# A change to a kernel

A Trainium2 kernel in raw Bass. Each change is traced through the code before it is run; then its result is given, and at the end why.

## The inputs

The reference program's inputs, by name, type and shape:

~~~text
x: float32 [3125, 256]
src: int32 [50000]
dst: int32 [50000]
L0_gnn_weight: float32 [256, 256]
L0_gnn_attn_l: float32 [4, 64]
L0_gnn_attn_r: float32 [4, 64]
L0_ffn_attention_mask: float32 [8, 1, 1, 128]
L0_ffn_wr: float32 [256, 1]
L0_ffn_br: float32 [1]
L0_ffn_w1: float32 [256, 1024]
L0_ffn_b1: float32 [1024]
L0_ffn_w2: float32 [1024, 256]
L0_ffn_b2: float32 [256]
L1_gnn_W: float32 [256, 256]
L1_gnn_b: float32 [256]
L1_ffn_W_fx: float32 [256, 512]
L1_ffn_b_fx: float32 [512]
L1_ffn_W_x: float32 [256, 512]
L1_ffn_b_x: float32 [512]
L1_ffn_W_slice: float32 [64, 64]
L1_ffn_b_slice: float32 [64]
L1_ffn_W_q: float32 [64, 64]
L1_ffn_W_k: float32 [64, 64]
L1_ffn_W_v: float32 [64, 64]
L1_ffn_W_out: float32 [512, 256]
L1_ffn_b_out: float32 [256]
L1_ffn_temperature: float32 [1, 8, 1, 1]
L2_gnn_W: float32 [256, 256]
L2_gnn_b: float32 [256]
L2_ffn_router_w: float32 [8, 256]
L2_ffn_w1: float32 [8, 256, 256]
L2_ffn_b1: float32 [8, 256]
L2_ffn_w2: float32 [8, 256, 256]
L2_ffn_b2: float32 [8, 256]
L3_gnn_W: float32 [256, 8, 32]
L3_gnn_att_src: float32 [8, 32]
L3_gnn_att_dst: float32 [8, 32]
L3_gnn_bias: float32 [256]
L3_ffn_Wr: float32 [256, 8]
L3_ffn_br: float32 [8]
L3_ffn_W1: float32 [8, 256, 512]
L3_ffn_b1: float32 [8, 512]
L3_ffn_W2: float32 [8, 512, 256]
L3_ffn_b2: float32 [8, 256]
L3_ffn_gamma: float32 [256]
L3_ffn_beta: float32 [256]
~~~

## The kernel

This version passes the check below. Parts that the changes do not touch are left out, as marked.

~~~python
import concourse.bass as bass
from concourse import mybir
from contextlib import ExitStack
F32 = mybir.dt.float32
I32 = mybir.dt.int32
BF16 = mybir.dt.bfloat16
ALU = mybir.AluOpType
ACT = mybir.ActivationFunctionType
AX = mybir.AxisListType
ds = bass.ds
P = 128
D = 256
# ... lines 13 to 15 left out
NT = (N_NODES + P - 1) // P
REST = N_NODES - (NT - 1) * P
CH = 5
NC = NT // CH
# ... lines 20 to 31 stand in the diff
S_GROUPS = SLOTS // GRP
LN_EPS = 1e-5
KSEL = 1561
CAP3 = float(-(-N_NODES * 5 // 4 // 8))
ORDER = ("g0", "f0", "g1", "t1", "g2", "m2", "g3", "f3", "n3")
GNNS = ("g0", "g1", "g2", "g3")
BIG_NUM = 3.0e38
AHEAD = 5
def tiles_before(st):
    return NT * ORDER.index(st)
def groups_at(q):
    return (T_GROUPS - q + TG - 1) // TG
def rows_before(st):
    return NT * GNNS.index(st)
class Chain:
    def __init__(self, sem):
        self.sem, self.done, self.turn = sem, 0, 0
    def mark(self, ins):
        ins.then_inc(self.sem, 1)
        self.done += 1
    def sync(self, eng):
        eng.wait_ge(self.sem, self.turn + self.done)
    def step(self, eng, ins):
        self.mark(ins)
        self.sync(eng)
# ... lines 57 to 61 left out
def build(nc, a, out):
    ctx = ExitStack()
    with ctx:
        def sb(name, shape, dt=F32):
            return ctx.enter_context(nc.sbuf_tensor(name, shape, dt))
        sems = {}
        def sem(name):
            if name not in sems:
                sems[name] = ctx.enter_context(nc.semaphore(name))
            return sems[name]
        X = sb("X", [P, NT * D])
        ACC = sb("ACC", [P, NT * ROW])
        BIG = sb("BIG", [P, 12800])
        XS = sb("XS", [P, CH * D])
        XT = sb("XT", [P, KB * CW])
        WA = sb("WA", [P, 4096])
        WB = sb("WB", [P, 4096])
        WG = sb("WG", [P, KB * 272])
        SW = sb("SW", [P, CH * 512])
# ... lines 81 to 87 stand in the diff
        ONES = sb("ONES", [P, P])
        IOTA = sb("IOTA", [P, P])
# ... lines 90 to 102 left out
        DINV = sb("DINV", [P, NT])
        DEG = sb("DEG", [P, NT])
        SMALL = sb("SMALL", [P, 6 * 200])
        IDN = sb("IDN", [P, 2 * NT], I32)
        SLI = sb("SLI", [P, 4], I32)
        SLF = sb("SLF", [P, 16])
        TMP = sb("TMP", [P, 2 * ROW])
        COEF = sb("COEF", [P, NT])
        CSTB = sb("CSTB", [P, 13 * D])
# ... lines 112 to 120 stand in the diff
        RANKROW = BIG[:, 5120:5120 + NT * P]
        JUNK = BIG[:, 5120 + NT * P:5120 + 2 * NT * P]
        HT = BIG[:, 0:8 * CW]
        dst2 = SW[:, 0:ET].bitcast(I32)
        dlo = SW[:, ET:2 * ET].bitcast(I32)
        dhi = SW[:, 2 * ET:3 * ET].bitcast(I32)
        dlob = SW[:, 3 * ET:3 * ET + ET // 2].bitcast(BF16)
        dhib = SW[:, 4 * ET:4 * ET + ET // 2].bitcast(BF16)
        HB = 7
        H_TURNS = ET // (2 * HB)
        H_EARLY = 8
        ob = OH[:, 0:HB * P].bitcast(BF16)
# ... lines 133 to 138 left out
        def tile(buf, t, w=D, stride=D):
            return buf[:, ds(t * stride, w)]
# ... lines 141 to 166 left out
        line = Chain(sem("dve_line"))
# ... lines 168 to 181 left out
        def _(sp):
# ... lines 183 to 191 left out
            sp.dma_start(tile_src[0:ET - 3 * P, 3 * P:4 * P], a["src"][3 * P * P:ET * P].rearrange("(p e) -> p e", e=P)).then_inc(sem("ld_tsrc"), 16)
# ... lines 193 to 196 left out
            def store_table(st):
                for c in range(NC):
                    sp.wait_ge(sem("rows"), rows_before(st) + AHEAD + (c + 1) * CH)
                    sp.dma_start(table[c * CW:(c + 1) * CW, :].rearrange("(t p) c -> p t c", p=P),
# ... lines 201 to 206 stand in the diff
                sp.dma_start(B1[:, 0:8], a["L0_ffn_b1"].rearrange("(b p) -> p b", p=P)).then_inc(sem("ld_f0"), 16)
            sp.dma_start(CSTB[:, 2 * D:3 * D], a["L0_ffn_b2"].partition_broadcast(P)).then_inc(sem("ld_f0"), 16)
            sp.dma_start(CSTB[:, 3 * D:4 * D], a["L0_ffn_wr"].rearrange("a b -> (a b)").partition_broadcast(P)).then_inc(sem("ld_f0"), 16)
            sp.dma_start(SLF[:, 15:16], a["L0_ffn_br"].partition_broadcast(P)).then_inc(sem("ld_f0"), 16)
# ... lines 211 to 213 left out
            sp.dma_start(RANKROW, wtab.rearrange("a b -> (a b)").partition_broadcast(P)).then_inc(sem("f0_rankrow"), 16)
            for n, name in ((4, "L1_gnn_b"), (5, "L2_gnn_b"), (6, "L3_gnn_bias"), (7, "L3_ffn_gamma"), (8, "L3_ffn_beta")):
# ... lines 216 to 222 stand in the diff
            for n, name in enumerate(("W_slice", "W_q", "W_k", "W_v")):
                sp.dma_start(WB[0:64, 64 * n:64 * n + 64], a["L1_ffn_" + name]).then_inc(sem("ld_t1"), 16)
# ... lines 225 to 230 left out
            sp.dma_start(BSL, a["L1_ffn_b_slice"].partition_broadcast(P)).then_inc(sem("ld_t1"), 16)
            sp.wait_ge(sem("t1_mout"), 1)
# ... lines 233 to 239 stand in the diff
            with nc.allow_non_contiguous_dma(reason="bias columns"):
                sp.dma_start(B1[:, :].rearrange("p (e b) -> p e b", e=8), a["L2_ffn_b1"].rearrange("e (b p) -> p e b", p=P)).then_inc(sem("ld_m2"), 16)
            sp.dma_start(ROUTER.rearrange("p (b e) -> p b e", b=KB), a["L2_ffn_router_wT"].rearrange("(b p) e -> p b e", p=P)).then_inc(sem("ld_m2"), 16)
            sp.wait_ge(sem("m2_b2zero"), 1)
            for j in range(CH):
# ... lines 245 to 251 stand in the diff
            sp.dma_start(WR.rearrange("p (b e) -> p b e", b=KB), a["L3_ffn_Wr"].rearrange("(b p) e -> p b e", p=P)).then_inc(sem("ld_wr"), 16)
            sp.dma_start(BR, a["L3_ffn_br"].partition_broadcast(P)).then_inc(sem("ld_wr"), 16)
            sp.wait_ge(sem("f3_chosen"), 1)
            e = [sp.value_load(CHOSEN[0:1, k:k + 1], min_val=0, max_val=7) for k in range(2)]
            one = lambda name, k: a[name][ds(e[k], 1)]
# ... lines 257 to 273 left out
        def _(g):
# ... lines 275 to 279 left out
                            pattern=[[-1, P]], channel_multiplier=1).then_inc(sem("cst"), 1)
            g.affine_select(out=LOWER[:, :], in_=ONES[:, :], compare_op=ALU.is_gt, fill=0.0, base=0,
# ... lines 282 to 292 stand in the diff
                g.indirect_dma_start(out=BIG[:, t * ROW:(t + 1) * ROW], out_offset=None, in_=table,
                                     in_offset=bass.IndirectOffsetOnAxis(ap=IDN[:, t:t + 1], axis=0)).then_inc(sem("g0_gathered"), 16)
                g.indirect_dma_start(out=ACC[:, t * ROW:(t + 1) * ROW], out_offset=None, in_=table,
                                     in_offset=bass.IndirectOffsetOnAxis(ap=IDN[:, NT + t:NT + t + 1], axis=0)).then_inc(sem("g0_gathered"), 16)
            g.wait_ge(sem("slot_tile"), 1)
            for k in range(4):
                g.indirect_dma_start(out=slot_src[:, k * P:(k + 1) * P], out_offset=None, in_=a["src"].rearrange("(t e) -> t e", e=P),
                                     in_offset=bass.IndirectOffsetOnAxis(ap=SLI[:, k:k + 1], axis=0)).then_inc(sem("ld_slots"), 16)
                g.indirect_dma_start(out=slot_dst[:, k * P:(k + 1) * P], out_offset=None, in_=a["dst"].rearrange("(t e) -> t e", e=P),
# ... lines 302 to 324 stand in the diff
            with g.Fori(0, NC) as c:
                for j in range(CH):
# ... lines 327 to 329 left out
                    g.tensor_tensor(WSUM, WSUM, SW[:, j * 512:(j + 1) * 512], ALU.add).then_inc(sem("t1_wsum"), 1)
            gather_tiles("g2", "a2")
            gather_slots("g3", "a3")
            with g.Fori(0, NC) as c:
                g.wait_ge(sem("a3_out"), c + 1)
                acc = ACC[:, ds(c * CH * ROW, CH * ROW)].rearrange("p (t c) -> p t c", c=ROW)[:, :, 0:D]
                g.tensor_tensor(acc, acc, CSTB[:, 6 * D:7 * D].unsqueeze(1).to_broadcast([P, CH, D]), ALU.add).then_inc(sem("a3_biased"), 1)
        @block.tensor
        def _(pe):
            pe.sem_inc(sem("tp"), AHEAD)
            pe.wait_ge(sem("cst"), 6)
            def turn(st, c, j):
# ... lines 342 to 345 left out
                    mm = pe.transpose(PB[j % 2][:, b * P:(b + 1) * P], XS[:, j * D + b * P:j * D + (b + 1) * P], IDENT[:, :])
# ... lines 347 to 352 stand in the diff
                        if at:
                            turn(st, *at)
# ... lines 355 to 360 stand in the diff
                        mm.then_inc(sem(f"{st}_mm"), 1)
                turn(st, 0, 0)
                turn(st, 0, 1)
                chunks(pe, body)
            hist = PB[7][:, 0:NT]
            def count(first, turns):
                with pe.Fori(0, turns) as i:
# ... lines 368 to 374 left out
            pe.sem_inc(sem("h_used"), 2)
# ... lines 376 to 393 left out
            def ffn(st, w1, w2, ready1, ready2):
                pe.sem_inc(sem(f"{st}_hid"), AHEAD)
# ... lines 396 to 426 left out
            def sum_slots(st, width):
                pe.sem_inc(sem(f"{st}_mm"), BODY)
                regs = [pe.alloc_register(f"{st}_tile{k}") for k in range(GRP)]
                def body(i, groups, tiles):
                    for q in range(groups):
                        n0 = (i * TG + q) * GRP
                        if q < tiles:
                            pe.wait_ge(sem(f"tiles_in{q}"), 16 * GRP * (i + 1 + (st == "a2") * groups_at(q)))
# ... lines 435 to 447 stand in the diff
            project("g1", D)
            sum_slots("a1", D)
            def slices(st):
                pe.wait_ge(sem("ld_t1"), 16 * 12)
                pe.wait_ge(sem("a1_acc"), BODY + SLOTS)
# ... lines 453 to 459 left out
                pe.sem_inc(sem(f"{st}_lg"), AHEAD)
                pe.sem_inc(sem(f"{st}_tok"), AHEAD)
# ... lines 462 to 482 left out
                def body(c, more):
                    for j in range(CH):
                        for k, part in ((2, lambda cc, jj: turn(st, cc, jj)), (1, logits)):
                            at = ahead(c, j, k, more)
                            if at:
                                part(*at)
                        tokens(c, j)
# ... lines 490 to 538 left out
            def experts(st):
                pe.sem_inc(sem(f"{st}_hid"), AHEAD)
# ... lines 541 to 586 left out
            def sum_attended(st):
                regs = [pe.alloc_register(f"{st}_win{k}") for k in range(GRP)]
# ... lines 589 to 606 left out
                pe.sem_inc(sem(f"{st}_mm"), BODY)
# ... lines 608 to 611 left out
                def body(i, end):
                    for q in range(NG):
                        g = i * NG + q
                        if q + 1 < end:
                            terms(g + 1, q + 1, (g + 1) * GRP)
                        pe.wait_ge(sem(f"{st}_scaled"), g + 1)
                        for k in range(GRP):
                            if k == 4 and q + 2 < end:
                                turned(g + 2, (q + 2) % NG, False)
                            n = i * BODY + q * GRP + k
                            pe.wait_ge(sem(f"{st}_acc"), BODY + n + 1 - 4)
                            pe.matmul(PB[k % 4][:, 0:ROW], OH4[:, (q * GRP + k) * P:(q * GRP + k + 1) * P],
                                      G[:, (q * GRP + k) * ROW:(q * GRP + k + 1) * ROW], start=True, stop=True).then_inc(sem(f"{st}_mm"), 1)
# ... lines 625 to 650 left out
        def _(act):
            act.sem_inc(sem("xt"), AHEAD)
            def ln_root(st):
                act.wait_ge(sem("var"), ORDER.index(st) + 1)
                act.activation(T1[:, :], VAR[:, :], ACT.Sqrt).then_inc(sem("std"), 1)
            def to_xt(st, c, j):
                act.wait_ge(sem("tp"), tiles_before(st) + AHEAD + c * CH + j + 1)
                act.activation(XT[:, :].rearrange("p (b n) -> p b n", b=KB)[:, :, j * P:(j + 1) * P],
                               PB[j % 2][:, 0:D].rearrange("p (b n) -> p b n", b=KB), ACT.Copy).then_inc(sem("xt"), 1)
            def project(st):
                with act.Fori(0, NC) as c:
# ... lines 662 to 667 stand in the diff
                    act.activation(BIG[:, ds(t * D, D)], ACC[:, ds(t * ROW, D)], ACT.Relu, scale=DINV[:, ds(t, 1)]).then_inc(sem(f"{st}_relu"), 1)
            def ffn(st, func, root=None):
                act.sem_inc(sem(f"{st}_act"), AHEAD)
                def body(c, more, first=False):
                    for h in range(8):
                        act.wait_ge(sem(f"{st}_hid"), AHEAD + c * 8 + h + 1)
                        k = 2 + 2 * (h % 2)
                        for s in range(2):
                            ins = act.activation(HT[:, h * CW + s * HALF:h * CW + (s + 1) * HALF], PB[k + s][:, 0:HALF], func, bias=B1[:, h:h + 1])
                        ins.then_inc(sem(f"{st}_act"), 1)
                        if h == 1 and root and not first:
                            root(c - 1)
                    if more:
                        for j in range(CH):
                            to_xt(st, c + 1, j)
# ... lines 683 to 692 left out
            project("g0")
            act.wait_ge(sem("deg"), 1)
            act.activation(DINV[:, :], VAR[:, :], ACT.Sqrt).then_inc(sem("dinv"), 1)
            act.wait_ge(sem("g0_logit"), 1)
            act.activation(ADS[:, 0:4 * NT], ADS[:, 0:4 * NT], ACT.Exp).then_inc(sem("g0_exp"), 1)
            ln_root("f0")
            act.wait_ge(sem("f0_scoreP"), 1)
# ... lines 700 to 706 stand in the diff
                    act.wait_ge(sem(f"{st}_lg"), AHEAD + c * CH + j + 1 - CH)
                    to_xt(st, c, j)
                def exps(c, j):
                    w = SW[:, j * 512:(j + 1) * 512]
                    act.wait_ge(sem(f"{st}_sub"), c * CH + j + 1)
                    act.activation(w, w, ACT.Exp).then_inc(sem(f"{st}_exp"), 1)
                def body(c, more):
                    for j in range(CH):
                        for k, part in ((2, turned), (1, exps)):
                            at = ahead(c, j, k, more)
                            if at:
                                part(*at)
                        to_swt(st, c * CH + j)
# ... lines 720 to 724 left out
                act.activation(ATT, ATT, ACT.Exp, scale=0.125).then_inc(sem(f"{st}_exp2"), 1)
            def to_swt(st, n):
                act.wait_ge(sem(f"{st}_tok"), AHEAD + n + 1)
                act.activation(SWT.rearrange("p (b n) -> p b n", b=4)[:, :, ds(n * P, P)], PB[7][:, :].rearrange("p (b n) -> p b n", b=4),
                               ACT.Copy).then_inc(sem(f"{st}_swt"), 1)
            relus("a1")
# ... lines 731 to 737 stand in the diff
            act.sem_inc(sem(f"{st}_act"), AHEAD)
            def body(c, more):
                act.wait_ge(sem(f"{st}_sub"), c + 1)
                act.activation(COMB, COMB, ACT.Exp).then_inc(sem(f"{st}_exp"), 1)
                for h in range(16):
                    act.wait_ge(sem(f"{st}_hid"), AHEAD + c * 16 + h + 1)
                    for s in range(2):
                        ins = act.activation(HT[:, (h % 4) * CW + s * HALF:(h % 4) * CW + (s + 1) * HALF], PB[2 + 2 * (h % 2) + s][:, 0:HALF],
                                             ACT.Gelu, bias=B1[:, h:h + 1])
                    ins.then_inc(sem(f"{st}_act"), 1)
                if more:
                    for j in range(CH):
                        to_xt(st, c + 1, j)
# ... lines 751 to 756 left out
            act.sem_inc(sem(f"{st}_z"), 1)
            def copy_turned(g, r):
                for s in range(2):
                    act.wait_ge(sem(f"{st}_turned"), 2 * g + s + 1)
                    act.activation(OHT[:, (r * 2 + s) * 512:(r * 2 + s + 1) * 512], PB[4 + s][:, :], ACT.Copy).then_inc(sem(f"{st}_tpc"), 1)
# ... lines 762 to 768 left out
            def body(i, end):
                for q in range(NG):
                    g = i * NG + q
                    if q + 2 < end:
                        copy_turned(g + 2, q % 2)
                    if q + 1 < end:
                        exps(g + 1, (q + 1) % NG)
# ... lines 776 to 783 left out
            def root(c):
                act.wait_ge(sem("var"), ORDER.index("n3") + c + 1)
# ... lines 786 to 789 left out
        def _(v):
            v.sem_inc(sem("rows"), AHEAD)
# ... lines 792 to 825 left out
            def moments(st):
# ... lines 827 to 836 left out
                v.wait_ge(sem("std"), ORDER.index(st) + 1)
# ... lines 838 to 841 left out
            def ln_apply(st, c, j, keep):
                t = c * CH + j
                v.wait_ge(sem("tp"), tiles_before(st) + AHEAD + t + 1 - CH)
                v.tensor_scalar(XS[:, j * D:(j + 1) * D], tile(X, t), MEAN[:, ds(t, 1)], RSTD[:, ds(t, 1)],
                                ALU.subtract, ALU.mult).then_inc(sem("xs"), 1)
                if keep:
                    line.mark(v.tensor_scalar(tile(X, t), tile(X, t), ONEP[:, ds(t, 1)], NMR[:, ds(t, 1)], ALU.mult, ALU.add))
            def attention_columns(dst, left, right, w, done):
# ... lines 850 to 853 left out
                v.sem_inc(sem(done), 1)
            v.wait_ge(sem("ld_x"), 32)
            v.wait_ge(sem("x_padded"), 1)
            ln_stats("g0")
# ... lines 858 to 863 stand in the diff
                        at = ahead(c, j, 3, more)
                        if at:
                            ln_apply(st, *at, False)
                        t = c * CH + j
                        v.wait_ge(sem(f"{st}_mm"), AHEAD + t + 1)
                        if scaled:
                            ins = v.tensor_scalar(tile(ACC, t, width, ROW), PB[2 + j][:, 0:width], DINV[:, ds(t, 1)], None, ALU.mult)
                        else:
                            ins = v.tensor_copy(tile(ACC, t, min(width, ROW), ROW), PB[2 + j][:, 0:min(width, ROW)])
                            if width > ROW:
                                ins = v.tensor_copy(AD[:, ds(t * 8, 8)], PB[2 + j][:, ROW:width])
                        ins.then_inc(sem("rows"), 1)
                for j in range(3):
                    ln_apply(st, 0, j, False)
                chunks(v, body)
# ... lines 879 to 888 left out
            line.step(v, v.tensor_copy(SMALL[:, 64:64 + NT].bitcast(I32), SMALL[:, 32:32 + NT]))
            line.step(v, v.tensor_scalar(SMALL[:, 96:96 + NT].bitcast(I32), SMALL[:, 64:64 + NT].bitcast(I32), 7, None, ALU.arith_shift_right))
            line.step(v, v.tensor_copy(SMALL[:, 128:128 + NT], SMALL[:, 96:96 + NT].bitcast(I32)))
# ... lines 892 to 895 left out
            line.step(v, v.tensor_reduce(SLF[:, 0:4], le, AX.X, ALU.add))
# ... lines 897 to 908 stand in the diff
            line.mark(v.tensor_copy(slot_srcf, slot_src))
            line.step(v, v.tensor_copy(slot_dstf, slot_dst))
            for k in range(4):
                ins = v.tensor_scalar(slot_dstf[:, k * P:(k + 1) * P], slot_dstf[:, k * P:(k + 1) * P], SLF[:, k:k + 1], None, ALU.subtract)
# ... lines 913 to 916 left out
            v.tensor_copy(SRCI[:, 0:SLOTS], PB[4][:, 0:SLOTS])
            v.tensor_copy(DREL[:, 0:SLOTS], PB[5][:, 0:SLOTS])
            v.tensor_copy(TSRC[:, 0:ET + GRP], PB[7][:, 0:ET + GRP])
# ... lines 920 to 922 left out
            v.tensor_copy(WROW[:, :], PB[6][0:1, 0:512]).then_inc(sem("slots_ready"), 1)
            v.wait_ge(sem("slots_ready"), 1)
# ... lines 925 to 932 left out
            v.tensor_tensor(al, al, T1[:, :].unsqueeze(2).to_broadcast([P, NT, 4]), ALU.subtract).then_inc(sem("g0_logit"), 1)
# ... lines 934 to 982 left out
            v.sem_inc(sem("f0_out"), AHEAD)
            for j in range(CH):
                ln_apply("f0", 0, j, True)
            for c in range(NC):
                if c + 1 < NC:
                    for j in range(CH):
                        ln_apply("f0", c + 1, j, True)
# ... lines 990 to 998 left out
                chunk_stats(c)
# ... lines 1000 to 1006 stand in the diff
                regs = [v.alloc_register(f"{st}_row{k}") for k in range(GRP)]
                def body(i, groups):
                    for q in range(groups):
                        n0 = (i * TG + q) * GRP
                        v.wait_ge(sem(f"{st}_mm"), BODY + n0)
                        onehot((q + 1) % 2, n0 + GRP)
                        v.load(regs, WROW[0:1, ds(n0, GRP)])
                        for k in range(GRP):
                            row = v.snap(regs[k], min_val=0, max_val=(NT - 1) * ROW)
                            v.wait_ge(sem(f"{st}_mm"), BODY + n0 + k + 1)
                            v.wait_ge(sem(f"{st}_acc"), BODY + n0 + k)
                            dst = ACC[:, ds(row, width)]
                            v.tensor_tensor(dst, dst, PB[k][:, 0:width], ALU.add).then_inc(sem(f"{st}_acc"), 1)
                with v.Fori(0, S_GROUPS // TG) as i:
                    body(i, TG)
                body(S_GROUPS // TG, S_GROUPS % TG)
                v.wait_ge(sem(f"{st}_acc"), BODY + SLOTS)
                for r in regs:
                    v.free_register(r)
# ... lines 1026 to 1032 stand in the diff
                line.step(v, v.tensor_tensor(T1[:, :], DEG[:, :], DINV[:, :], ALU.mult))
                with v.Fori(0, NC) as c:
                    line.enter(c, CH)
                    for j in range(CH):
                        t = c * CH + j
                        line.mark(v.scalar_tensor_tensor(tile(ACC, t, D, ROW), bias, T1[:, ds(t, 1)], tile(ACC, t, D, ROW), ALU.mult, ALU.add))
# ... lines 1039 to 1041 left out
                with v.Fori(0, NC) as c:
# ... lines 1043 to 1065 left out
            v.sem_inc(sem(f"{st}_lgc"), AHEAD)
# ... lines 1067 to 1069 left out
            def shift(c, j):
# ... lines 1071 to 1077 left out
                v.tensor_tensor(g8(w), g8(w), SMALL[:, j * 8:j * 8 + 8].unsqueeze(2).to_broadcast([P, 8, 64]), ALU.subtract).then_inc(sem(f"{st}_sub"), 1)
            def normalise(c, j):
# ... lines 1080 to 1085 left out
                v.tensor_scalar(sm, sm, MASK[:, ds(n, 1)], None, ALU.mult).then_inc(sem(f"{st}_rs"), 1)
                v.wait_ge(sem(f"{st}_rs"), n + 1)
                v.tensor_tensor(g8(w), g8(w), sm.unsqueeze(2).to_broadcast([P, 8, 64]), ALU.mult).then_inc(sem(f"{st}_sw"), 1)
            def body(c, more):
                for j in range(CH):
                    at = ahead(c, j, 3, more)
                    if at:
                        apply(*at)
                    normalise(c, j)
                    at = ahead(c, j, 1, more)
                    if at:
                        shift(*at)
# ... lines 1098 to 1123 left out
            v.tensor_tensor(g8(ATT), g8(PB[5][0:64, :]), smb, ALU.subtract).then_inc(sem(f"{st}_sub2"), 1)
# ... lines 1125 to 1162 left out
            v.memset(ACC[:, 0:CH * D], 0.0).then_inc(sem(f"{st}_b2zero"), 1)
            moments(st)
            v.wait_ge(sem("ld_m2"), 16 * 9)
            v.sem_inc(sem(f"{st}_out"), AHEAD)
            v.sem_inc(sem(f"{st}_b2"), AHEAD)
# ... lines 1168 to 1175 left out
            def body(c, more):
                v.wait_ge(sem(f"{st}_logits"), c + 1)
                line.step(v, v.tensor_reduce(BEST, r8(PB[1][:, 0:8 * CH]), AX.X, ALU.max))
                v.tensor_tensor(r8(COMB), r8(PB[1][:, 0:8 * CH]), wide(BEST), ALU.subtract).then_inc(sem(f"{st}_sub"), 1)
# ... lines 1180 to 1208 left out
                for k in range(3):
                    w = min(512, CH * D - k * 512)
                    xx = X[:, ds(c * CH * D + k * 512, w)]
                    ins = v.tensor_tensor(xx, xx, PB[3 + k][:, 0:w], ALU.add)
# ... lines 1213 to 1226 left out
            v.wait_ge(sem("rows"), rows_before(st) + AHEAD + NT)
# ... lines 1228 to 1230 left out
            v.sem_inc(sem(f"{st}_umax"), 1)
# ... lines 1232 to 1241 left out
            v.wait_ge(sem("table_stored"), (GNNS.index(st) + 1) * NC * 16)
            line.step(v, v.memset(ACC[:, :], 0.0))
            st = "a3"
            v.sem_inc(sem(f"{st}_acc"), BODY)
            r8 = lambda buf: buf.rearrange("p (k h) -> p k h", h=8)
            def onehot(r, first):
                v.tensor_tensor(OH4[:, r * GRP * P:(r + 1) * GRP * P].rearrange("p (k n) -> p k n", k=GRP),
                                IOTA[:, :].unsqueeze(1).to_broadcast([P, GRP, P]),
                                DREL[:, ds(first, GRP)].unsqueeze(2).to_broadcast([P, GRP, P]), ALU.is_equal).then_inc(sem(f"{st}_oh"), 1)
            def logits(g, r, gathered):
                v.wait_ge(sem(f"{st}_in{r}"), gathered)
                v.wait_ge(sem(f"{st}_ad"), g + 1)
                rows = G[:, r * GRP * ROW:(r + 1) * GRP * ROW].rearrange("p (k c) -> p k c", c=ROW)
                terms = PB[6 + r % 2][:, 0:16 * GRP].rearrange("p (k c) -> p k c", c=16)
                z, low = r8(TMP[:, (r % 2) * 64:(r % 2 + 1) * 64]), r8(TMP[:, 128:192])
# ... lines 1257 to 1259 left out
                v.tensor_tensor(z, z, terms[:, :, 8:16], ALU.subtract).then_inc(sem(f"{st}_z"), 1)
            def scale(g, r, first, count):
                if first == 0:
                    v.wait_ge(sem(f"{st}_exp"), g + 1)
                for k in range(first, first + count):
                    row = G[:, (r * GRP + k) * ROW:(r * GRP + k + 1) * ROW]
                    chans = row[:, 0:D].rearrange("p (h d) -> p h d", h=8)
                    ins = v.tensor_tensor(chans, chans, row[:, D:D + 8].unsqueeze(2).to_broadcast([P, 8, 32]), ALU.mult)
# ... lines 1268 to 1273 left out
            regs = [v.alloc_register(f"{st}_row{k}") for k in range(GRP)]
            per = 3
            def body(i, end):
                for q in range(NG):
                    g = i * NG + q
                    n0 = i * BODY + q * GRP
                    v.wait_ge(sem(f"{st}_mm"), BODY + n0)
# ... lines 1281 to 1283 left out
                    for k in range(GRP):
# ... lines 1285 to 1290 left out
                        row = v.snap(regs[k], min_val=0, max_val=(NT - 1) * ROW)
                        v.wait_ge(sem(f"{st}_mm"), BODY + n0 + k + 1)
                        v.wait_ge(sem(f"{st}_acc"), BODY + n0 + k)
# ... lines 1294 to 1300 left out
            v.wait_ge(sem(f"{st}_acc"), BODY + SLOTS)
# ... lines 1302 to 1310 left out
            def body(c, more):
                if more:
                    scaled_sums(c + 1)
                v.wait_ge(sem("a3_biased"), c + 1)
                line.step(v, v.scalar_tensor_tensor(chunk(X, c), chunk(ACC, c, D, ROW), 0.0, chunk(X, c), ALU.max, ALU.add))
                chunk_stats(c)
# ... lines 1317 to 1327 left out
            v.tensor_scalar(OH[0:1, D:2 * D], PB[0][0:1, 0:D], 1.0 / N_NODES, None, ALU.mult).then_inc(sem(f"{st}_mean_sb"), 1)
# ... lines 1329 to 1335 left out
            def softmax8(n):
                line.step(v, v.tensor_reduce(S1, R, AX.X, ALU.max))
                v.tensor_scalar(R, R, S1, None, ALU.subtract).then_inc(sem(f"{st}_sub"), 1)
# ... lines 1339 to 1357 left out
            v.tensor_scalar(SMALL[:, 48:49], B2_, B1_, None, ALU.subtract).then_inc(sem(f"{st}_sub"), 1)
# ... lines 1359 to 1371 left out
            v.sem_inc(sem(f"{st}_out"), AHEAD)
# ... lines 1373 to 1384 left out
            def finish(c):
                v.wait_ge(sem("std"), ORDER.index("n3") + c + 1)
# ... lines 1387 to 1396 left out
            def body(c, first, more):
                v.wait_ge(sem("xs"), tiles_before(st) + c * CH + CH)
                for j in range(CH):
                    line.mark(v.tensor_tensor(tile(ACC, c * CH + j, D, ROW), XS[:, j * D:(j + 1) * D], CSTB[:, 0:D], ALU.add))
                line.sync(v)
                if more:
                    for j in range(CH):
                        ln_apply(st, c + 1, j, False)
                if not first:
                    finish(c - 1)
                for j in range(CH):
                    t = c * CH + j
                    o = tile(ACC, t, D, ROW)
                    v.wait_ge(sem(f"{st}_y"), t + 1)
                    v.tensor_tensor(o, PB[6 + j % 2][:, 0:D], o, ALU.add).then_inc(sem(f"{st}_out"), 1)
                    v.wait_ge(sem(f"{st}_out"), AHEAD + t + 1)
                    v.bn_stats(tile(ST6, t, 6, 6), o).then_inc(sem("bn"), 1)
                out_moments(c)
# ... lines 1415 to 1443 left out
~~~

## The check

Each version is built for the chip and then run in the instruction-level simulator with its race detector on. The run must end, and the outputs must be finite and agree with the reference within bounds. A version can fail by a data race, a semaphore race, a deadlock, NaN or inf, wrong values, a read of memory that it has not written, or a refusal by the build. The simulator fills memory that was never written with NaN and refuses most reads of bytes that still belong to an earlier tile.

## Change 1, to the kernel above

~~~diff
--- before.py
+++ after.py
@@ -20,12 +20,13 @@
 CW = CH * P
 HALF = CW // 2
 ROW = 264
+W3 = 3 * D
 ET = 392
 SLOTS = 416
 GRP = 8
 NG = 4
 BODY = GRP * NG
-TG = 6
+TG = 4
 RING = TG * GRP
 TURNS = SLOTS // BODY
 T_GROUPS = ET // GRP
@@ -81,7 +82,7 @@
         OH = sb("OH", [P, 2 * GRP * P])
         SRCI = sb("SRCI", [P, SLOTS + GRP * NG], I32)
         DREL = sb("DREL", [P, SLOTS + GRP * NG])
-        IDX = sb("IDX", [P, 1], I32)
+        IDX = sb("IDX", [P, TG * GRP], I32)
         WROW = sb("WROW", [1, 512], I32)
         TROW = sb("TROW", [1, 512], I32)
         IDENT = sb("IDENT", [P, P])
@@ -112,9 +113,13 @@
         B1 = sb("B1", [P, 16])
         PB = [ctx.enter_context(nc.psum_tensor(f"PB{i}", [P, 512], F32)) for i in range(8)]
         table = nc.dram_tensor("table", (NT * P, ROW), F32, kind="Internal").ap()
+        parts = nc.dram_tensor("parts", (NT * P, W3), BF16, kind="Internal").ap()
         wtab = nc.dram_tensor("wtab", (1, NT * P), F32, kind="Internal").ap()
         G = BIG[:, 0:BODY * ROW]
-        GT = BIG[:, 0:RING * ROW]
+        GT = BIG[:, 0:RING * W3 // 2].bitcast(BF16)
+        SPLIT = BIG[:, 0:NT * W3 // 2].bitcast(BF16)
+        REST1 = SW[:, 0:2 * D]
+        OHB = OH[:, 0:GRP * P].bitcast(BF16)
         TSRC = CSTB[:, 0:ET + GRP].bitcast(I32)
         tile_src = SW[:, 2048:2560].bitcast(I32)
         tile_srcf = SW[:, 0:512]
@@ -201,6 +206,12 @@
                                  ACC[:, c * CH * ROW:(c + 1) * CH * ROW].rearrange("p (t c) -> p t c", c=ROW)).then_inc(sem("table_stored"), 16)
                     sp.wait_ge(sem("table_stored"), (GNNS.index(st) * NC + c + 1) * 16)
             store_table("g0")
+            def store_parts(st):
+                for c in range(NC):
+                    sp.wait_ge(sem(f"{st}_lo"), (c + 1) * CH)
+                    sp.dma_start(parts[c * CW:(c + 1) * CW, :].rearrange("(t p) c -> p t c", p=P),
+                                 SPLIT[:, c * CH * W3:(c + 1) * CH * W3].rearrange("p (t c) -> p t c", c=W3)).then_inc(sem("table_stored"), 16)
+                    sp.wait_ge(sem("table_stored"), (GNNS.index(st) * NC + c + 1) * 16)
             sp.dma_start(WA[:, 0:KB * 1024].rearrange("p (b c) -> p b c", b=KB), a["L0_ffn_w1"].rearrange("(b p) c -> p b c", p=P)).then_inc(sem("ld_f0"), 16)
             sp.dma_start(WB[:, 0:8 * D].rearrange("p (b c) -> p b c", b=8), a["L0_ffn_w2"].rearrange("(b p) c -> p b c", p=P)).then_inc(sem("ld_f0"), 16)
             with nc.allow_non_contiguous_dma(reason="bias columns"):
@@ -216,7 +227,7 @@
                 sp.dma_start(CSTB[:, n * D:(n + 1) * D], a[name].partition_broadcast(P)).then_inc(sem("ld_bias"), 16)
             sp.wait_ge(sem("g0_mm"), AHEAD + NT)
             sp.dma_start(wg[:, :, 0:D], a["L1_gnn_W"].rearrange("(b p) c -> p b c", p=P)).then_inc(sem("ld_wg"), 16)
-            store_table("g1")
+            store_parts("g1")
             sp.wait_ge(sem("f0_y"), NT)
             sp.dma_start(WA[:, 1024:2048].rearrange("p (b c) -> p b c", b=KB), a["L1_ffn_W_fx"].rearrange("(b p) c -> p b c", p=P)).then_inc(sem("ld_t1"), 16)
             sp.dma_start(WA[0:64, 2048:4096].rearrange("p (h c) -> p h c", h=8), a["L1_ffn_W_xT"].rearrange("(h p) c -> p h c", p=64)).then_inc(sem("ld_t1"), 16)
@@ -233,7 +244,7 @@
             sp.dma_start(MM[64:P, :], MO).then_inc(sem("t1_moved"), 16)
             sp.wait_ge(sem("g1_mm"), AHEAD + NT)
             sp.dma_start(wg[:, :, 0:D], a["L2_gnn_W"].rearrange("(b p) c -> p b c", p=P)).then_inc(sem("ld_wg"), 16)
-            store_table("g2")
+            store_parts("g2")
             sp.wait_ge(sem("t1_out"), NT)
             sp.dma_start(WA[:, :].rearrange("p (e b c) -> p e b c", e=8, b=KB), a["L2_ffn_w1"].rearrange("e (b p) c -> p e b c", p=P)).then_inc(sem("ld_m2"), 16)
             sp.dma_start(WB[:, :].rearrange("p (e b c) -> p e b c", e=8, b=KB), a["L2_ffn_w2"].rearrange("e (b p) c -> p e b c", p=P)).then_inc(sem("ld_m2"), 16)
@@ -245,7 +256,7 @@
                 sp.dma_start(B2D[j * 8:(j + 1) * 8, j * D:(j + 1) * D], a["L2_ffn_b2"]).then_inc(sem("ld_m2"), 16)
             sp.wait_ge(sem("g2_mm"), AHEAD + NT)
             sp.dma_start(wg[:, :, 0:D], a["L3_gnn_W"].rearrange("(b p) h d -> p b (h d)", p=P)).then_inc(sem("ld_wg"), 16)
-            sp.wait_ge(sem("a2_mm"), BODY + SLOTS)
+            sp.wait_ge(sem("a2_ix"), T_GROUPS + 1)
             sp.dma_start(CSTB[:, 0:D], a["L3_gnn_att_src"].rearrange("h d -> (h d)").partition_broadcast(P)).then_inc(sem("ld_wg"), 16)
             sp.dma_start(CSTB[:, D:2 * D], a["L3_gnn_att_dst"].rearrange("h d -> (h d)").partition_broadcast(P)).then_inc(sem("ld_wg"), 16)
             store_table("g3")
@@ -282,11 +293,6 @@
                             pattern=[[-1, P]], channel_multiplier=1).then_inc(sem("cst"), 1)
             g.affine_select(out=MASK[:, :], in_=ONES[:, 0:NT], compare_op=ALU.is_gt, fill=0.0, base=N_NODES,
                             pattern=[[-P, NT]], channel_multiplier=-1).then_inc(sem("cst"), 1)
-            g.memset(IDX[:, :], 0).then_inc(sem("idx_zero"), 1)
-            g.wait_ge(sem("idx_zero"), 1)
-            g.indirect_dma_start(out=BIG[:, 0:D], out_offset=None, in_=a["x"],
-                                 in_offset=bass.IndirectOffsetOnAxis(ap=IDX[:, :], axis=0)).then_inc(sem("first_gather"), 16)
-            g.wait_ge(sem("first_gather"), 16)
             g.wait_ge(sem("table_stored"), 16 * NC)
             g.wait_ge(sem("ld_idn"), 32)
             for t in range(NT):
@@ -302,23 +308,39 @@
                                      in_offset=bass.IndirectOffsetOnAxis(ap=SLI[:, k:k + 1], axis=0)).then_inc(sem("ld_slots"), 16)
             def gather_slots(tb, st):
                 g.wait_ge(sem("table_stored"), (GNNS.index(tb) + 1) * NC * 16)
-                for n in range(SLOTS):
-                    q = n // GRP % NG
-                    if n % GRP == 0:
+                g.wait_ge(sem("slots_ready"), 1)
+                g.tensor_copy(IDX[:, 0:GRP], SRCI[:, 0:GRP]).then_inc(sem(f"{st}_ix"), 1)
+                with g.Fori(0, TURNS) as i:
+                    for q in range(NG):
+                        n = i * BODY + q * GRP
+                        r = (q + 1) % NG
                         g.wait_ge(sem(f"{st}_mm"), BODY + n - 2 * GRP)
-                    k = n % BODY
-                    g.indirect_dma_start(out=G[:, k * ROW:(k + 1) * ROW], out_offset=None, in_=table,
-                                         in_offset=bass.IndirectOffsetOnAxis(ap=SRCI[:, n:n + 1], axis=0)).then_inc(sem(f"{st}_in{q}"), 16)
+                        g.wait_ge(sem(f"{st}_ix"), i * NG + q + 1)
+                        g.tensor_copy(IDX[:, r * GRP:(r + 1) * GRP], SRCI[:, ds(n + GRP, GRP)]).then_inc(sem(f"{st}_ix"), 1)
+                        for k in range(q * GRP, (q + 1) * GRP):
+                            g.indirect_dma_start(out=G[:, k * ROW:(k + 1) * ROW], out_offset=None, in_=table,
+                                                 in_offset=bass.IndirectOffsetOnAxis(ap=IDX[:, k:k + 1], axis=0)).then_inc(sem(f"{st}_in{q}"), 16)
+                g.wait_ge(sem(f"{st}_ix"), TURNS * NG + 1)
             def gather_tiles(tb, st):
                 g.wait_ge(sem("table_stored"), (GNNS.index(tb) + 1) * NC * 16)
                 g.wait_ge(sem("slots_ready"), 1)
-                for n in range(ET):
-                    q = n // GRP % TG
-                    if n % GRP == 0:
-                        g.wait_ge(sem(f"{st}_mm"), BODY + n - 2 * GRP)
-                    k = n % RING
-                    g.indirect_dma_start(out=GT[:, k * ROW:(k + 1) * ROW], out_offset=None, in_=table,
-                                         in_offset=bass.IndirectOffsetOnAxis(ap=TSRC[:, n:n + 1], axis=0)).then_inc(sem(f"tiles_in{q}"), 16)
+                g.tensor_copy(IDX[:, 0:GRP], TSRC[:, 0:GRP]).then_inc(sem(f"{st}_ix"), 1)
+                def body(i, groups):
+                    for q in range(groups):
+                        n = (i * TG + q) * GRP
+                        r = (q + 1) % TG
+                        g.wait_ge(sem(f"{st}_ix"), i * TG + q + 1)
+                        g.tensor_copy(IDX[:, r * GRP:(r + 1) * GRP], TSRC[:, ds(n + GRP, GRP)]).then_inc(sem(f"{st}_ix"), 1)
+                        for k in range(q * GRP, (q + 1) * GRP):
+                            if k % 4 == 0:
+                                g.wait_ge(sem(f"{st}_mm"), BODY + n + k - q * GRP - 4)
+                            g.indirect_dma_start(out=GT[:, k * W3:(k + 1) * W3], out_offset=None, in_=parts,
+                                                 in_offset=bass.IndirectOffsetOnAxis(ap=IDX[:, k:k + 1], axis=0)).then_inc(sem(f"tiles_in{q}"), 16)
+                with g.Fori(0, T_GROUPS // TG) as i:
+                    body(i, TG)
+                if T_GROUPS % TG:
+                    body(T_GROUPS // TG, T_GROUPS % TG)
+                g.wait_ge(sem(f"{st}_ix"), T_GROUPS + 1)
             gather_tiles("g1", "a1")
             g.sem_inc(sem("t1_wsum"), AHEAD)
             g.wait_ge(sem("t1_fold"), 1)
@@ -347,6 +369,8 @@
                 mm.then_inc(sem("tp"), 1)
             def project(st, width):
                 pe.sem_inc(sem(f"{st}_mm"), AHEAD)
+                if st in ("g1", "g2"):
+                    pe.sem_inc(sem(f"{st}_hi"), AHEAD)
                 def body(c, more):
                     for j in range(CH):
                         at = ahead(c, j, 2, more)
@@ -355,6 +379,8 @@
                         n = c * CH + j
                         pe.wait_ge(sem("xt"), tiles_before(st) + AHEAD + n + 1)
                         pe.wait_ge(sem("rows"), rows_before(st) + AHEAD + n + 1 - CH)
+                        if st in ("g1", "g2"):
+                            pe.wait_ge(sem(f"{st}_hi"), AHEAD + n + 1 - CH)
                         for b in range(KB):
                             mm = pe.matmul(PB[2 + j][:, 0:width], XT[:, b * CW + j * P:b * CW + (j + 1) * P],
                                            WG[:, b * GW:b * GW + width], start=(b == 0), stop=(b == KB - 1))
@@ -435,13 +461,17 @@
                         pe.wait_ge(sem(f"{st}_oh"), i * TG + q + 1)
                         pe.load(regs, TROW[0:1, ds(n0, GRP)])
                         for k in range(GRP):
-                            t = pe.snap(regs[k], min_val=0, max_val=(RING - 1) * ROW)
+                            t = pe.snap(regs[k], min_val=0, max_val=(RING - 1) * W3)
                             pe.wait_ge(sem(f"{st}_acc"), BODY + n0 + k + 1 - GRP)
-                            pe.matmul(PB[k][:, 0:width], OH[:, ((q % 2) * GRP + k) * P:((q % 2) * GRP + k + 1) * P],
-                                      GT[:, ds(t, width)], start=True, stop=True).then_inc(sem(f"{st}_mm"), 1)
-                with pe.Fori(0, S_GROUPS // TG) as i:
+                            for part in range(3):
+                                mm = pe.matmul(PB[k][:, 0:width], OHB[:, ((q % 2) * GRP + k) * P:((q % 2) * GRP + k + 1) * P],
+                                               GT[:, ds(t + part * D, width)], start=(part == 0), stop=(part == 2))
+                            mm.then_inc(sem(f"{st}_mm"), 1)
+                with pe.Fori(0, T_GROUPS // TG) as i:
                     body(i, TG, TG)
-                body(S_GROUPS // TG, S_GROUPS % TG, T_GROUPS % TG)
+                body(T_GROUPS // TG, TG, T_GROUPS % TG)
+                if S_GROUPS % TG:
+                    body(S_GROUPS // TG, S_GROUPS % TG, T_GROUPS % TG)
                 for r in regs:
                     pe.free_register(r)
             pe.wait_ge(sem("ld_wg"), 16)
@@ -662,6 +692,19 @@
                     for j in range(CH):
                         act.wait_ge(sem(f"{st}_mm"), AHEAD + c * CH + j + 1 - CH)
                         to_xt(st, c, j)
+            def project_parts(st):
+                for n in range(NT):
+                    act.wait_ge(sem(f"{st}_mm"), AHEAD + n + 1 - CH)
+                    to_xt(st, n // CH, n % CH)
+                    if n:
+                        parts_of(st, n - 1)
+                parts_of(st, NT - 1)
+            def parts_of(st, n):
+                act.wait_ge(sem(f"{st}_mm"), AHEAD + n + 1)
+                act.wait_ge(sem("dinv"), 1)
+                act.activation(SPLIT[:, n * W3:n * W3 + D], PB[2 + n % CH][:, 0:D], ACT.Copy, scale=DINV[:, n:n + 1]).then_inc(sem(f"{st}_hi"), 1)
+                act.wait_ge(sem(f"{st}_rest"), n + 1)
+                act.activation(SPLIT[:, n * W3 + D:n * W3 + 2 * D], REST1[:, (n % 2) * D:(n % 2 + 1) * D], ACT.Copy).then_inc(sem(f"{st}_mid"), 1)
             def relus(st):
                 act.wait_ge(sem(f"{st}_acc"), BODY + SLOTS)
                 with act.Fori(0, NT) as t:
@@ -700,7 +743,7 @@
             act.activation(TMP[0:NT, 0:P], PB[2][0:NT, 0:P], ACT.Copy).then_inc(sem("f0_scoreT"), 1)
             ffn("f0", ACT.Gelu_apprx_tanh)
             ln_root("g1")
-            project("g1")
+            project_parts("g1")
             def slices(st):
                 act.sem_inc(sem(f"{st}_swt"), AHEAD)
                 def turned(c, j):
@@ -731,7 +774,7 @@
             ln_root("t1")
             slices("t1")
             ln_root("g2")
-            project("g2")
+            project_parts("g2")
             relus("a2")
             st = "m2"
             ln_root(st)
@@ -858,6 +901,30 @@
             v.wait_ge(sem("ld_w0"), 16 * 3)
             v.wait_ge(sem("h_used"), 2 + 2 * H_EARLY)
             attention_columns(lambda b, k: WG[:, b * GW + D + 4 * k:b * GW + D + 4 * k + 4], CSTB[:, 0:D], CSTB[:, D:2 * D], 4, "g0_weights")
+            def project_parts(st):
+                def row(t):
+                    v.wait_ge(sem(f"{st}_mm"), AHEAD + t + 1)
+                    v.tensor_scalar(tile(ACC, t, D, ROW), PB[2 + t % CH][:, 0:D], DINV[:, t:t + 1], None, ALU.mult).then_inc(sem("rows"), 1)
+                def rest(t):
+                    v.wait_ge(sem("rows"), rows_before(st) + AHEAD + t + 1)
+                    v.wait_ge(sem(f"{st}_hi"), AHEAD + t + 1)
+                    v.tensor_tensor(REST1[:, (t % 2) * D:(t % 2 + 1) * D], tile(ACC, t, D, ROW), SPLIT[:, t * W3:t * W3 + D], ALU.subtract).then_inc(sem(f"{st}_rest"), 1)
+                def low(t):
+                    v.wait_ge(sem(f"{st}_rest"), t + 1)
+                    v.wait_ge(sem(f"{st}_mid"), t + 1)
+                    v.tensor_tensor(SPLIT[:, t * W3 + 2 * D:t * W3 + 3 * D], REST1[:, (t % 2) * D:(t % 2 + 1) * D], SPLIT[:, t * W3 + D:t * W3 + 2 * D],
+                                    ALU.subtract).then_inc(sem(f"{st}_lo"), 1)
+                for t in range(3):
+                    ln_apply(st, 0, t, False)
+                for t in range(NT + 2):
+                    if t + 3 < NT:
+                        ln_apply(st, (t + 3) // CH, (t + 3) % CH, False)
+                    if t < NT:
+                        row(t)
+                    if 0 <= t - 2:
+                        low(t - 2)
+                    if 0 <= t - 1 < NT:
+                        rest(t - 1)
             def project(st, width, scaled):
                 def body(c, more):
                     for j in range(CH):
@@ -897,12 +964,12 @@
             line.step(v, v.tensor_tensor(SLF[:, 8:12], IOTAP[:, :], SLF[:, 0:4], ALU.subtract))
             line.step(v, v.tensor_scalar(SLF[:, 8:12], SLF[:, 8:12], float(ET - 1), None, ALU.min))
             v.tensor_copy(SLI[:, :], SLF[:, 8:12]).then_inc(sem("slot_tile"), 1)
-            line.step(v, v.tensor_scalar(SMALL[:, 0:4], SLF[:, 8:12], 1366.0, None, ALU.mult))
+            line.step(v, v.tensor_scalar(SMALL[:, 0:4], SLF[:, 8:12], 2048.0, None, ALU.mult))
             line.step(v, v.tensor_copy(SMALL[:, 4:8].bitcast(I32), SMALL[:, 0:4]))
             line.step(v, v.tensor_scalar(SMALL[:, 8:12].bitcast(I32), SMALL[:, 4:8].bitcast(I32), 16, None, ALU.arith_shift_right))
             line.step(v, v.tensor_copy(SMALL[:, 0:4], SMALL[:, 8:12].bitcast(I32)))
             line.step(v, v.scalar_tensor_tensor(SLF[:, 8:12], SMALL[:, 0:4], -float(RING), SLF[:, 8:12], ALU.mult, ALU.add))
-            line.mark(v.tensor_scalar(SLF[:, 8:12], SLF[:, 8:12], float(ROW), None, ALU.mult))
+            line.mark(v.tensor_scalar(SLF[:, 8:12], SLF[:, 8:12], float(W3), None, ALU.mult))
             line.mark(v.tensor_scalar(SLF[:, 4:8], SLF[:, 0:4], float(ROW), None, ALU.mult))
             line.step(v, v.tensor_scalar(SLF[:, 0:4], SLF[:, 0:4], float(P), None, ALU.mult))
             v.wait_ge(sem("ld_slots"), 8 * 16)
@@ -1000,7 +1067,7 @@
             def sum_slots(st, width):
                 v.sem_inc(sem(f"{st}_acc"), BODY)
                 def onehot(half, first):
-                    v.tensor_tensor(OH[:, half * GRP * P:(half + 1) * GRP * P].rearrange("p (k n) -> p k n", k=GRP),
+                    v.tensor_tensor(OHB[:, half * GRP * P:(half + 1) * GRP * P].rearrange("p (k n) -> p k n", k=GRP),
                                     IOTA[:, :].unsqueeze(1).to_broadcast([P, GRP, P]),
                                     DREL[:, ds(first, GRP)].unsqueeze(2).to_broadcast([P, GRP, P]), ALU.is_equal).then_inc(sem(f"{st}_oh"), 1)
                 onehot(0, 0)
@@ -1026,7 +1093,7 @@
             def gcn(st, sums, bias):
                 moments(st)
                 v.wait_ge(sem("dinv"), 1)
-                project(st, D, True)
+                project_parts(st)
                 v.wait_ge(sem("table_stored"), (GNNS.index(st) + 1) * NC * 16)
                 v.wait_ge(sem("rows"), rows_before(st) + AHEAD + NT)
                 v.wait_ge(sem("ld_bias"), 16 * 5)
~~~

### Trace

1. Hunks, in order.
- Constants: `W3 = 768`; `TG` 6 to 4, so `RING` 32.
- `IDX` grows to [P, 32].
- New DRAM `parts`; views `GT`, `SPLIT` (BIG), `REST1` (SW 0:512), `OHB` (OH).
- SP: `store_parts`, used for g1 and g2; the att loads now wait on `a2_ix`.
- Pool: warm-up gather removed; `gather_slots` and `gather_tiles` staged through `IDX`, `{st}_ix`.
- PE: `{st}_hi` seed and wait in `project`; three matmuls per slot in `sum_slots`; new trip counts.
- ACT: `project_parts`, `parts_of`, with `_hi`, `_rest`, `_mid`.
- DVE: `project_parts` with `row`, `rest`, `low`; the ring constants 2048.0, RING, W3; onehot into `OHB`; `gcn` calls the new projection.

2. Sizes. `JUNK` ends at 5120 + 256·NT inside 12800, so NT ≤ 30. `SPLIT` needs 384·NT ≤ 11520 columns. `GT` is 32·384 = 12288. Both fit BIG. `OHB` is 1024 fp32 columns, or 2048 bf16, exactly two halves of 1024. `IDX` adds only 124 bytes per partition.

3. Ring index. Is s mod 32 right? s·2048 >> 16 is floor(s/32), since 65536/2048 = 32. Then (s − 32·floor)·768 peaks at 31·768 = 23808, equal to `(RING - 1) * W3`. The last slice ends at 24576, the size of `GT`. Closed.

4. Trip counts. ET = 392 gives T_GROUPS 49; SLOTS = 416 gives S_GROUPS 52. PE: 12 trips of (4, 4), then `body(12, 4, 1)`, and 52 % 4 = 0 skips the last call. Total 52 slot groups and 49 tile groups. DVE: 13 full trips, then `body(13, 0)`, empty. `groups_at` gives 13, 12, 12, 12 = 49, matching Pool's 12 trips plus one group. `_ix` receives 1 + 49 = 50 increments, equal to `T_GROUPS + 1`. The last copy reads TSRC 392:400, the end of `ET + GRP`. Closed.

5. Gather overwrite. Tile n overwrites tile n−32 after `mm` shows n−4 slots (the first of each four). Could a slot behind still need the old tile? A slot index exceeds its tile index by at most SLOTS − ET = 24 on the sizing of the padding. For the fourth tile, n+3−32+24 = n−5, within the n−4 finished slots. The slots this wait counts all lie in groups before the tile's own, and the gathers of those tile groups are already issued, so this wait does not block itself. `IDX` row r is rewritten while it belongs to the group TG−1 back. Whether those gathers have consumed the offsets follows from the matmuls: with q's copy issued, the group three back has been waited on only through `mm` at BODY + (n−8) + 4 − 4 = n−8 slots, which covers tile groups whose gathers those slots consumed. The 24-slot lag can leave the newest tiles unconsumed by a matmul; the completion link there is loose. It remains a possible race on the offset read, not a certain one.

6. Split arithmetic. hi = bf16(PSUM·DINV), rest = ACC − hi, mid = bf16(rest), low = rest − mid. The one-hot is exact in bf16, and three products accumulate in fp32 with start on part 0 and stop on part 2. The matmul operands are both bf16. Values hold.

7. PSUM reads of `PB[2+j]`. `row(t)` waits `{st}_mm` ≥ AHEAD+t+1 and reads the bank on DVE; `parts_of(st, t)` waits the same value and reads it on ACT. Does anything order them? Nothing in either function does for tile 0: `hi` does not wait on `rows`. The Trainium skill, under PSUM, counts ScalarE-read against VectorE-read in one bank and quadrant as a collision. This is a fault on schedules where they overlap; whether the simulator reports two reads is not shown. PE's overwrite is covered, since it waits both `rows` and `_hi`.

8. The three-engine pipeline of `project_parts("g1")`. DVE iteration t issues ln_apply(t+3), row(t), low(t−2), rest(t−1). ACT iteration n issues to_xt(n), then parts_of(n−1), whose second half waits `_rest` ≥ n, that is rest(n−1). PE issues turn(t+2) ahead of mm(t), by `at = ahead(c, j, 2, more)`; turn(0) and turn(1) precede the body.
- t = 0: ln 3, row(0) waits mm(0), which follows turn(2). turn(2) writes PB[0] after to_xt(0). ACT reaches to_xt(0) and to_xt(1) freely.
- t = 1: row(1) waits mm(1), behind turn(3), writing PB[1] after to_xt(1). ACT passed to_xt(1) before parts_of(0). Then rest(0) runs and parts_of(0) finishes.
- t = 2: row(2) waits mm(2), behind turn(4), into PB[0], last read by to_xt(2). ACT reaches to_xt(2) after parts_of(0), which needs only rest(0). Good. Then low(0), rest(1).
- t = 3: row(3) waits mm(3), behind turn of (c=1, j=0), tile 5.

9. Tile 5 goes to which bank? `PB[j % 2]` with j = 0 is PB[0]. Tile 4 has j = 4, also PB[0]. CH is odd, so the two consecutive tiles share the bank. turn(5) may overwrite it only after to_xt(4) has read it. The waits of `turn` are in omitted lines, yet the passing version needs that order: `to_xt` reads `PB[j % 2]` on ACT, and no printed wait before turn(5) on PE covers xt of tile 4 (mm(2) waited only for tile 2, and ln_apply(5) waits only tp of tile 0). So `turn` must itself wait for xt of tile 4.

10. Where does ACT reach to_xt(4)? At n = 4, after parts_of(2) of n = 3. parts_of(2) waits `_rest` ≥ 3, which is rest(2). DVE issues rest(2) at t = 3, after row(3). row(3) waits `g1_mm` ≥ AHEAD+4, which is mm(3). mm(3) stands behind turn(5) on PE. turn(5) waits for to_xt(4). The ring is turn(5) → to_xt(4) → parts_of(2) → rest(2) → row(3) → mm(3) → turn(5).

11. Can a seed break it? `_rest` gets no `sem_inc` seed. `_hi` is seeded, but no wait in the ring uses it. AHEAD in `g1_mm` is included in both sides. Formerly ACT's projection had only `to_xt`, waiting mm of tile n−5, so it ran ahead and the ring did not exist. Engine streams are in order, so no later to_xt can pass the blocked wait.

12. Weighing. The ring in step 10 is met in the first chunk of g1 on every schedule. The unordered PSUM reads of step 7 come slightly earlier, at tile 0, but depend on timing and on reporting of read pairs. The offset reuse in step 5 comes later. The forecast is that PE, ACT and DVE stop waiting on each other at tile 5; the uncertainty lies in the omitted waits of `turn` and in a bank conflict being reported first.

Verdict before the run: it deadlocks (chance of passing: 11 in 100).

### Result

The version failed with a data race.

~~~text
PsumBankConflict: PSUM bank conflict (core 0): Activation READ(PB2) and the earlier DVE READ(PB2) both use PSUM bank 2, partitions 0-31, and nothing orders them: the earlier instruction is DVE instruction #576 and engine Activation is only synchronized with DVE instructions through #574.
Prior Instruction I-9710 : DVE TensorScalarPtr wait:S[g1_mm]>=6 out=[dt.float32@ACC_set:[[6600, 128], [1, 256]]] in=[dt.float32@PB2_set:[[512, 128], [1, 256]], dt.float32@DINV_set:[[25, 128], [1, 1]]] op0=AluOpType.mult reverse0=False op1=AluOpType.bypass reverse1=False apply_transpose=False is_tensor_scalar_addr=False is_scalar_tensor_tensor=False is_tensor_tensor_scan=False negate_second_output=False  update:S[rows]++1
Current Instruction I-7537 : ACT Activation wait:S[dinv]>=1 out=[dt.bfloat16@BIG_set:[[25600, 128], [1, 256]]] in=[dt.float32@PB2_set:[[512, 128], [1, 256]], 0, dt.float32@DINV_set:[[25, 128], [1, 1]], 0] func=ActivationFunctionType.Copy  update:S[g1_hi]++1
~~~

## Trying a fix

Step 7 found it: `row(0)`, the DVE read after `g1_mm` >= 6 (`AHEAD + 1`), and `parts_of` share PB2; ACT is synchronized only through DVE #574, not #576. `parts_of` needs a `rows` wait. Step 10's ring is mended too: ACT's parts lag two tiles.

~~~diff
--- before.py
+++ after.py
@@ -697,9 +697,11 @@
                     act.wait_ge(sem(f"{st}_mm"), AHEAD + n + 1 - CH)
                     to_xt(st, n // CH, n % CH)
-                    if n:
-                        parts_of(st, n - 1)
+                    if n > 1:
+                        parts_of(st, n - 2)
+                parts_of(st, NT - 2)
                 parts_of(st, NT - 1)
             def parts_of(st, n):
                 act.wait_ge(sem(f"{st}_mm"), AHEAD + n + 1)
+                act.wait_ge(sem("rows"), rows_before(st) + AHEAD + n + 1)
                 act.wait_ge(sem("dinv"), 1)
                 act.activation(SPLIT[:, n * W3:n * W3 + D], PB[2 + n % CH][:, 0:D], ACT.Copy, scale=DINV[:, n:n + 1]).then_inc(sem(f"{st}_hi"), 1)
~~~

Each ACT read now follows the DVE read of its bank, and PE's next write still waits for both. With the lag, `rest(n-2)` needs at most `turn(n+1)`, hence `to_xt(n)`, which ACT issues before `parts_of(n-2)`; the ring is open. `low(t-2)` is reached too. All parts still run once per tile. The remaining risk is a hidden fault in the staged gathers or reused SW and BIG columns. Chance of passing: 72 in 100.

The patched version passed the check.

The run confirms that the check accepts the `rows` wait and the lag together; the patched version was not run on a chip. The `rows` wait cures the reported conflict. The lag was not tested alone: the ring it opens rests on an inferred wait in the left-out lines of `turn`. Issuing `rest(t - 1)` before `row(t)` would open that ring too, by the printed lines; that order was not run.

## Why change 1 failed

The rule comes from the message and the Trainium skill's PSUM page: two engines on one bank and quadrant must be ordered, two reads included; sharing one producer's wait does not order them. Before the change DVE alone read `PB[2 + j]` in these projections, and PE's wait on `rows` covered it.

A chip would be harmed when the reads overlap, which can happen since one matmul releases both: the page measured PSUM_COLLISION and wrong data for ScalarE read against VectorE read.

The trace in hindsight. Step 7 found the faulty pair, but step 12 ranked it below the ring. Step 7's "on schedules where they overlap" holds for harm on a chip but not for the check, whose message goes by order; step 12 then said that such reads "depend on timing and on reporting of read pairs". Yet the skill page that step 7 cited includes read pairs, and both waits printed for tile 0 take the same `g1_mm` value, so the pair is unordered on every schedule. It also precedes tile 5, which should have put the read pair of step 7 first.

The ring of steps 9 and 10 was not shown by a run: the race ended the failing run first, and the ring rests on an inferred wait inside `turn`. If that wait exists, the failing version has the ring. The patched version does not: `to_xt(4)` there follows only `parts_of(st, 1)` and earlier parts, and `rest(1)` needs mm(2), which PE issues before turn(5).

Step 5's doubt about IDX was false. When row r is rewritten, slots through n−9 are done, and PE had waited on `tiles_in{q}` for tile groups through n/8 − 2. The group held in row r, n/8 − 3, had therefore landed.

To carry over. When a change brings a second engine to a PSUM bank and quadrant, to read or to write, check that one access waits, directly or through a chain of waits, on the other's completion; a shared wait on the matmul does not order them. Rank an unordered pair at the first tile above a ring that forms several tiles later.
